# Activation scales taken directly from the row maxima: quantiser multiplier, dequantisation factor and bias inverse redivided between the vector and gpsimd engines

A Trainium2 kernel in raw Bass, reviewed for correctness before it was run.

## The reference

~~~python
import numpy as np
import jax
import jax.numpy as jnp
def _softmax(x, axis=-1):
    return jax.nn.softmax(x, axis=axis)
def _gelu(x):
    return jax.nn.gelu(x, approximate=True)
def _silu(x):
    return jax.nn.silu(x)
def _sigmoid(x):
    return jax.nn.sigmoid(x)
def _layernorm(x, axis=-1, eps=1e-05):
    m = jnp.mean(x, axis=axis, keepdims=True)
    v = jnp.var(x, axis=axis, keepdims=True)
    return (x - m) / jnp.sqrt(v + eps)
def _scatter_add(tgt, idx, src, axis=0):
    return tgt.at[idx].add(src)
def _segment_sum(src, seg, n):
    return jax.ops.segment_sum(src, seg, n)
kernel_name = 'mk_adaln_ffn_d1_seqx_r4_2a9412'
def setup_inputs(seed: int=0):
    np.random.seed(seed)
    _w = jnp.asarray
    def _rec_inputs():
        import jax
        import jax.numpy as jnp
        _rk = jax.random.key(seed)
        x = -0.000125 + 0.9999 * jax.random.normal(jax.random.fold_in(_rk, 1), (2, 1024, 256), jnp.float32)
        _lenS = 1024 - jax.random.randint(jax.random.fold_in(_rk, 7), (2,), 0, max(1, 1024 // 4) + 1, jnp.int32)
        _lenS2 = 1024 - jax.random.randint(jax.random.fold_in(_rk, 8), (2,), 0, max(1, 1024 // 4) + 1, jnp.int32)
        cond_512 = 0.0061147 + 1.02565 * jax.random.normal(jax.random.fold_in(_rk, 11), (2, 128), jnp.float32)
        return (x, cond_512)
    x, cond_512 = _rec_inputs()
    def _L0_cond_setup():
        import jax, jax.numpy as jnp
        import numpy as np
        B, S, D, H, C = (8, 1024, 256, 64, 128)
        INIT_RANGE = 0.01
        key = jax.random.key(seed)
        ks = jax.random.split(key, 6)
        return {'hidden_states': jax.random.normal(ks[0], (B, S, D), dtype=jnp.float32), 'conditions': jax.random.normal(ks[1], (B, C), dtype=jnp.float32), 'down_project': jax.random.normal(ks[2], (D, H), dtype=jnp.float32) * INIT_RANGE, 'down_gamma': jax.random.normal(ks[3], (C, H), dtype=jnp.float32), 'down_beta': jnp.zeros((C, H), dtype=jnp.float32), 'up_project': jax.random.normal(ks[4], (H, D), dtype=jnp.float32) * INIT_RANGE, 'up_gamma': jax.random.normal(ks[5], (C, D), dtype=jnp.float32), 'up_beta': jnp.zeros((C, D), dtype=jnp.float32)}
    _L0_cond_all = _L0_cond_setup()
    _L0_cond_in = {k: v for k, v in _L0_cond_all.items() if k in ('down_project', 'down_gamma', 'down_beta', 'up_project', 'up_gamma', 'up_beta')}
    del _L0_cond_all
    def _L0_ffn_setup():
        import jax, jax.numpy as jnp
        import numpy as np
        EPS = 1e-05
        def rmsnorm(x):
            return x * jax.lax.rsqrt(jnp.mean(x * x, axis=-1, keepdims=True) + EPS)
        def act_quant(x):
            scale = 127.0 / jnp.clip(jnp.max(jnp.abs(x), axis=-1, keepdims=True), 1e-05)
            q = jnp.clip(jnp.round(x * scale), -128.0, 127.0) / scale
            return x + jax.lax.stop_gradient(q - x)
        def weight_quant(w):
            scale = 1.0 / jnp.clip(jnp.mean(jnp.abs(w)), 1e-05)
            q = jnp.clip(jnp.round(w * scale), -1.0, 1.0) / scale
            return w + jax.lax.stop_gradient(q - w)
        def bitlinear(x, w, b):
            xq = act_quant(rmsnorm(x))
            wq = weight_quant(w)
            return jnp.einsum('bsd,fd->bsf', xq, wq) + b
        key = jax.random.key(seed)
        k0, k1, k2 = jax.random.split(key, 3)
        B, S, D, F = (2, 2048, 256, 1024)
        x = jax.random.normal(k0, (B, S, D), dtype=jnp.float32)
        w1 = jax.random.normal(k1, (F, D), dtype=jnp.float32) * (1.0 / np.sqrt(D))
        b1 = jnp.zeros((F,), dtype=jnp.float32)
        w2 = jax.random.normal(k2, (D, F), dtype=jnp.float32) * (1.0 / np.sqrt(F))
        b2 = jnp.zeros((D,), dtype=jnp.float32)
        return {'x': x, 'w1': w1, 'b1': b1, 'w2': w2, 'b2': b2}
    _L0_ffn_all = _L0_ffn_setup()
    _L0_ffn_in = {k: v for k, v in _L0_ffn_all.items() if k in ('w1', 'b1', 'w2', 'b2')}
    del _L0_ffn_all
    return {'x': x, 'cond_512': cond_512, 'L0_cond_down_project': _L0_cond_in['down_project'], 'L0_cond_down_gamma': _L0_cond_in['down_gamma'], 'L0_cond_down_beta': _L0_cond_in['down_beta'], 'L0_cond_up_project': _L0_cond_in['up_project'], 'L0_cond_up_gamma': _L0_cond_in['up_gamma'], 'L0_cond_up_beta': _L0_cond_in['up_beta'], 'L0_ffn_w1': _L0_ffn_in['w1'], 'L0_ffn_b1': _L0_ffn_in['b1'], 'L0_ffn_w2': _L0_ffn_in['w2'], 'L0_ffn_b2': _L0_ffn_in['b2']}
def reference(x, cond_512, L0_cond_down_project, L0_cond_down_gamma, L0_cond_down_beta, L0_cond_up_project, L0_cond_up_gamma, L0_cond_up_beta, L0_ffn_w1, L0_ffn_b1, L0_ffn_w2, L0_ffn_b2):
    import jax
    import jax.numpy as jnp
    def _L0_cond_ref(hidden_states, conditions, down_project, down_gamma, down_beta, up_project, up_gamma, up_beta):
        import jax, jax.numpy as jnp
        import numpy as np
        B, S, D, H, C = (8, 1024, 256, 64, 128)
        INIT_RANGE = 0.01
        dg = conditions @ down_gamma
        db = conditions @ down_beta
        ug = conditions @ up_gamma
        ub = conditions @ up_beta
        w_down = down_project[None, :, :] * dg[:, None, :] + db[:, None, :]
        down = jnp.einsum('bsd,bdh->bsh', hidden_states, w_down)
        act = jax.nn.relu(down)
        w_up = up_project[None, :, :] * ug[:, None, :] + ub[:, None, :]
        up = jnp.einsum('bsh,bhd->bsd', act, w_up)
        return up + hidden_states
    def _L0_ffn_ref(x, w1, b1, w2, b2):
        import jax, jax.numpy as jnp
        import numpy as np
        EPS = 1e-05
        def rmsnorm(x):
            return x * jax.lax.rsqrt(jnp.mean(x * x, axis=-1, keepdims=True) + EPS)
        def act_quant(x):
            scale = 127.0 / jnp.clip(jnp.max(jnp.abs(x), axis=-1, keepdims=True), 1e-05)
            q = jnp.clip(jnp.round(x * scale), -128.0, 127.0) / scale
            return x + jax.lax.stop_gradient(q - x)
        def weight_quant(w):
            scale = 1.0 / jnp.clip(jnp.mean(jnp.abs(w)), 1e-05)
            q = jnp.clip(jnp.round(w * scale), -1.0, 1.0) / scale
            return w + jax.lax.stop_gradient(q - w)
        def bitlinear(x, w, b):
            xq = act_quant(rmsnorm(x))
            wq = weight_quant(w)
            return jnp.einsum('bsd,fd->bsf', xq, wq) + b
        h = bitlinear(x, w1, b1)
        h = jax.nn.gelu(h, approximate=False)
        return bitlinear(h, w2, b2)
    x = x + _L0_ffn_ref(_L0_cond_ref(x, cond_512, L0_cond_down_project, L0_cond_down_gamma, L0_cond_down_beta, L0_cond_up_project, L0_cond_up_gamma, L0_cond_up_beta), L0_ffn_w1, L0_ffn_b1, L0_ffn_w2, L0_ffn_b2)
    return x
_drawn_inputs = setup_inputs
def setup_inputs(seed=0):
    import zlib
    import numpy as np
    out = dict(_drawn_inputs(seed))
    spreads = {'L0_cond_down_beta': (0.0, 0.349),
     'L0_cond_up_beta': (0.0, 0.1),
     'L0_ffn_b1': (0.0, 0.1),
     'L0_ffn_b2': (0.0, 0.1)}
    factors = {'L0_cond_down_project': 8.0,
     'L0_cond_down_gamma': 8.0,
     'L0_cond_up_project': 4.16,
     'L0_cond_up_gamma': 3.907}
    for name, (base, spread) in spreads.items():
        noise = np.random.default_rng([zlib.crc32(name.encode()), seed]).standard_normal(out[name].shape)
        drawn = base * np.exp(spread * noise) if base else spread * noise
        out[name] = jnp.asarray(drawn.astype(out[name].dtype))
    for name, factor in factors.items():
        out[name] = (out[name] * factor).astype(out[name].dtype)
    return out
~~~

## The kernel before

This version passed the check below.

~~~python
import concourse.bass as bass
from concourse import mybir
from contextlib import ExitStack
P = 128
SLOTS = 2
PAIRS = 8
D, H, F = 256, 64, 1024
DK, FK = D // P, F // P
HALF = 512
Q_MAX, EPS, TINY = 127.0, 1e-5, 1e-5
ROUND = 12582912.0
OFFSET = 1536.0
MAGIC = ROUND + 0x6600
FIRST_LOOPED, LAST_LOOPED = 1, PAIRS - 4
def adaln_ffn(nc, x_tok, x_dim, down_pack, up_pack, w1_t, w2_t, b1_rows, b2_rows, out):
    F32, F16, BF16 = mybir.dt.float32, mybir.dt.float16, mybir.dt.bfloat16
    ALU, ACT, AX = mybir.AluOpType, mybir.ActivationFunctionType, mybir.AxisListType
    with ExitStack() as ctx:
        def sb(name, shape, dt=F32):
            return ctx.enter_context(nc.sbuf_tensor(name, shape, dt))
        def pb(name, shape, dt=F32):
            return ctx.enter_context(nc.psum_tensor(name, shape, dt))
        def sem(name):
            return ctx.enter_context(nc.semaphore(name))
        x = sb("x", [P, PAIRS, SLOTS, D])
        xd = sb("xd", [P, PAIRS, DK, SLOTS, P])
        y = sb("y", [P, PAIRS, SLOTS, D])
        g = sb("g", [P, PAIRS, SLOTS, F])
        dpk = sb("dpk", [P, 2 + 2 * H + DK * H])
        upk = sb("upk", [P, 3 * D])
        cond = sb("cond", [P, SLOTS, P])
        wd = sb("wd", [P, SLOTS, DK, H])
        wu_gamma = sb("wu_gamma", [P, D])
        wu = sb("wu", [P, SLOTS, D])
        act = sb("act", [P, PAIRS, P])
        act_now = sb("act_now", [P, P])
        w1 = sb("w1", [P, DK, F])
        w2 = sb("w2", [P, FK, D])
        w1q = sb("w1q", [P, DK, F], F16)
        w2q = sb("w2q", [P, FK, D], F16)
        w2s = sb("w2s", [P, D], F16)
        b1f = sb("b1f", [P, F])
        b2 = sb("b2", [P, D])
        q1 = sb("q1", [P, SLOTS, D])
        q2 = sb("q2", [P, SLOTS, F])
        q1t = sb("q1t", [P, SLOTS, DK, P], F16)
        q2t = sb("q2t", [P, SLOTS, FK, P], F16)
        inv = sb("inv", [P, SLOTS, P], BF16)
        invt = sb("invt", [P, SLOTS, P], BF16)
        junk = sb("junk", [P, SLOTS, F], BF16)
        junk_y = sb("junk_y", [P, SLOTS, D], BF16)
        ident = sb("ident", [P, P], F16)
        identb = sb("identb", [P, P], BF16)
        ones = sb("ones", [P, P])
        round_col = sb("round_col", [P, 1])
        neg_offset = sb("neg_offset", [P, P], F16)
        NS = 2 * SLOTS
        neg_half = sb("neg_half", [P, NS])
        ms = sb("ms", [P, NS])
        mx = sb("mx", [P, PAIRS + 2, NS])
        var = sb("var", [P, NS])
        rms = sb("rms", [P, NS])
        top = sb("top", [P, NS])
        step = sb("step", [P, NS])
        scale = sb("scale", [P, NS])
        m = sb("m", [P, NS])
        ws = sb("ws", [P, NS])
        iws = sb("iws", [P, NS])
        deq = sb("deq", [P, PAIRS + 2, NS])
        rest = sb("rest", [P, 3, SLOTS])
        asum = sb("asum", [P, 4])
        h0 = pb("h0", [P, F])
        h1 = pb("h1", [P, F])
        h_ps = [h0, h1]
        q2t_ps = pb("q2t_ps", [P, FK, P], F16)
        out_ps = pb("out_ps", [P, SLOTS, D])
        up_ps = pb("up_ps", [P, SLOTS, D])
        q1t_ps = pb("q1t_ps", [P, 2 * HALF], F16)
        q1t_view = q1t_ps[:, 0:SLOTS * DK * P].rearrange("p (s k t) -> p s k t", s=SLOTS, k=DK)
        invt_view = q1t_ps[:, HALF:HALF + SLOTS * P].bitcast(BF16).rearrange("p (s t) -> p s t", s=SLOTS)
        dcond_ps = h0[:, 0:SLOTS * 2 * H].rearrange("p (s a n) -> p s a n", s=SLOTS, a=2)
        ucond_ps = h1[:, 0:2 * D]
        wsum_ps = [q1t_ps[:, 0:2].bitcast(F32), up_ps[:, 0, 0:1]]
        q2t_flat = q2t_ps[:, :, :].rearrange("p k t -> p (k t)").bitcast(F32)
        out_flat = out_ps[:, :, :].rearrange("p s n -> p (s n)")
        GROUPS = [(0, 1, h0[:, HALF:HALF + P]), (1, 1, q2t_flat[:, 0:P]), (2, 2, q2t_flat[:, 0:2 * P]),
                  (4, 4, out_flat[:, 0:4 * P])]
        dpk_in, upk_in, w1_in, w2_in = sem("dpk_in"), sem("upk_in"), sem("w1_in"), sem("w2_in")
        b1_zero, b1_in, b2_in = sem("b1_zero"), sem("b1_in"), sem("b2_in")
        x_in = [sem(f"x_in{i}") for i in range(len(GROUPS))]
        xd_in = [sem(f"xd_in{i}") for i in range(len(GROUPS))]
        pool_set, dve_set = sem("pool_set"), sem("dve_set")
        ident_set = sem("ident_set")
        cond_set, dcond_done, ucond_done = sem("cond_set"), sem("dcond_done"), sem("ucond_done")
        wd_scaled, wd_ready, wu_scaled, wu_ready = sem("wd_scaled"), sem("wd_ready"), sem("wu_scaled"), sem("wu_ready")
        down_done, act_ready = sem("down_done"), sem("act_ready")
        asum_act, asum_dve = sem("asum_act"), sem("asum_dve")
        wsum_done, ws_ready, iws_ready = sem("wsum_done"), sem("ws_ready"), sem("iws_ready")
        w_round_act = sem("w_round_act")
        w1_round, w1_low, w1_ready = sem("w1_round"), sem("w1_low"), sem("w1_ready")
        w2_round, w2_low, w2_ready = sem("w2_round"), sem("w2_low"), sem("w2_ready")
        w2s_summed, w2s_ready = sem("w2s_summed"), sem("w2s_ready")
        b1_rest, round_set = sem("b1_rest"), sem("round_set")
        act_copied, up_done, y_ready, xb_ready = sem("act_copied"), sem("up_done"), sem("y_ready"), sem("xb_ready")
        ysq_done, ymax_done = sem("ysq_done"), sem("ymax_done")
        gsq_done, gmax_done = sem("gsq_done"), sem("gmax_done")
        var_done, rms_done, top_done, step_done = sem("var_done"), sem("rms_done"), sem("top_done"), sem("step_done")
        deq_done, scale_done, m_ready = sem("deq_done"), sem("scale_done"), sem("m_ready")
        inv_done, inv_part = sem("inv_done"), sem("inv_part")
        inv_ready = sem("inv_ready")
        q1_ready, q1t_done = sem("q1_ready"), sem("q1t_done")
        q1t_ready, invt_ready = sem("q1t_ready"), sem("invt_ready")
        ffn1_done = [sem(f"ffn1_done{s}") for s in range(SLOTS)]
        gelu_done = [sem(f"gelu_done{s}") for s in range(SLOTS)]
        q2_ready = [sem(f"q2_ready{s}") for s in range(SLOTS)]
        q2t_done = [sem(f"q2t_done{s}") for s in range(SLOTS)]
        q2t_ready = [sem(f"q2t_ready{s}") for s in range(SLOTS)]
        ffn2_done = [sem(f"ffn2_done{s}") for s in range(SLOTS)]
        out_ready, stored = sem("out_ready"), sem("stored")
        passed = sem("passed")
        def exists(k):
            return not isinstance(k, int) or 0 <= k < PAIRS
        def wait(eng, semaphore, count):
            if not isinstance(count, int) or count > 0:
                eng.wait_ge(semaphore, count)
        def apart(eng):
            eng.sem_inc(passed, 1)
        def run(eng, step_of, before=lambda j: None):
            for j in range(-3, FIRST_LOOPED):
                before(j)
                step_of(j)
            before(FIRST_LOOPED)
            with eng.Fori(FIRST_LOOPED, LAST_LOOPED + 1) as j:
                step_of(j)
            for j in range(LAST_LOOPED + 1, PAIRS + 1):
                step_of(j)
        def low_half(words):
            return words.bitcast(F16).rearrange("p (n two) -> p n two", two=2)[:, :, 0]
        def upper_half(words):
            return words.bitcast(BF16).rearrange("p (n two) -> p n two", two=2)[:, :, 1]
        block = ctx.enter_context(nc.Block())
        @block.sync
        def _(sp):
            def load_group(n):
                at, count, _ = GROUPS[n]
                sp.dma_start(xd[:, at:at + count], x_dim[:, at:at + count]).then_inc(xd_in[n], 16)
                sp.dma_start(x[:, at:at + count], x_tok[:, at:at + count]).then_inc(x_in[n], 16)
            sp.dma_start(dpk[:], down_pack).then_inc(dpk_in, 16)
            sp.dma_start(upk[:], up_pack).then_inc(upk_in, 16)
            sp.wait_ge(b1_zero, 1)
            sp.dma_start(b1f[64:67, :], b1_rows).then_inc(b1_in, 16)
            load_group(0)
            sp.dma_start(w1[:], w1_t).then_inc(w1_in, 16)
            load_group(1)
            sp.dma_start(w2[:], w2_t).then_inc(w2_in, 16)
            load_group(2)
            sp.dma_start(b2[:], b2_rows).then_inc(b2_in, 16)
            load_group(3)
            def store(j):
                if exists(j - 1):
                    sp.wait_ge(out_ready, j)
                    sp.dma_start(out[:, j - 1], x[:, j - 1]).then_inc(stored, 16)
            run(sp, store)
            sp.wait_ge(stored, 16 * PAIRS)
        @block.tensor
        def _(pe):
            def conditioning():
                pe.wait_ge(cond_set, 1)
                for s in range(SLOTS):
                    mm = pe.matmul(dcond_ps[:, s].rearrange("p a n -> p (a n)"), cond[:, s, :], dpk[:, 2:2 + 2 * H],
                                   start=True, stop=True)
                mm.then_inc(dcond_done, 1)
                pe.wait_ge(upk_in, 16)
                for s in range(SLOTS):
                    mm = pe.matmul(ucond_ps[H * s:H * (s + 1), :], cond[:, s, 0:H], upk[:, 0:2 * D],
                                   start=True, stop=True)
                mm.then_inc(ucond_done, 1)
            def down(n):
                at, count, bank = GROUPS[n]
                pe.wait_ge(xd_in[n], 16)
                pe.wait_ge(wd_ready, 1)
                for k in range(DK):
                    for s in range(SLOTS):
                        mm = pe.matmul(bank[H * s:H * (s + 1), :], wd[:, s, k, :], xd[:, at:at + count, k, s, :],
                                       start=(k == 0), stop=(k == DK - 1))
                mm.then_inc(down_done, 1)
            def weight_sum(n):
                pe.wait_ge(asum_act, n + 1)
                pe.wait_ge(asum_dve, n + 1)
                for k in range(2):
                    mm = pe.matmul(wsum_ps[n], ones[:, :], asum[:, 2 * n + k:2 * n + k + 1], start=(k == 0), stop=(k == 1))
                mm.then_inc(wsum_done, 1)
            def up(k):
                wait(pe, act_copied, k + 1)
                wait(pe, y_ready, k)
                if isinstance(k, int) and k == 0:
                    pe.wait_ge(wu_ready, 1)
                pe.matmul(up_ps[:, :, :].rearrange("p s n -> p (s n)"), act_now[:, :],
                          wu[:, :, :].rearrange("p s n -> p (s n)"), start=True, stop=True).then_inc(up_done, 1)
            def transpose_q1(k):
                wait(pe, q1_ready, k + 1)
                wait(pe, inv_ready, k + 1)
                wait(pe, q1t_ready, k)
                wait(pe, invt_ready, k)
                for s in range(SLOTS):
                    for c in range(DK):
                        pe.transpose(q1t_view[:, s, c, :], low_half(q1[:, s, P * c:P * (c + 1)]), ident[:, :])
                for s in range(SLOTS):
                    mm = pe.transpose(invt_view[:, s, :], inv[:, s, :], identb[:, :])
                mm.then_inc(q1t_done, 1)
            def first_layer(j, s):
                wait(pe, q1t_ready, j + 1)
                wait(pe, gelu_done[s], j)
                for c in range(DK):
                    if isinstance(j, int) and j == 0:
                        pe.wait_ge(w1_ready, c + 1)
                    for n in range(F // HALF):
                        cols = slice(HALF * n, HALF * (n + 1))
                        pe.matmul(h_ps[s][:, cols], q1t[:, s, c, :], w1q[:, c, cols], start=(c == 0), stop=False)
                if s == 0:
                    wait(pe, invt_ready, j + 1)
                if isinstance(j, int) and j == 0:
                    pe.wait_ge(b1_rest, 2)
                for n in range(F // HALF):
                    cols = slice(HALF * n, HALF * (n + 1))
                    mm = pe.matmul(h_ps[s][:, cols], invt[:, s, :], upper_half(b1f[:, cols]), start=False, stop=True)
                mm.then_inc(ffn1_done[s], 1)
            def transpose_q2(j, s):
                wait(pe, q2_ready[s], j + 1)
                wait(pe, q2t_ready[1 - s], j if s == 0 else j + 1)
                for c in range(FK):
                    mm = pe.transpose(q2t_ps[:, c, :], low_half(q2[:, s, P * c:P * (c + 1)]), ident[:, :])
                mm.then_inc(q2t_done[s], 1)
            def second_layer(j, s):
                wait(pe, q2t_ready[s], j + 1)
                wait(pe, out_ready, j)
                if isinstance(j, int) and j == 0 and s == 0:
                    pe.wait_ge(w2_ready, 2)
                    pe.wait_ge(w2s_ready, 1)
                pe.matmul(out_ps[:, s, :], neg_offset[:, :], w2s[:, :], start=True, stop=False)
                for c in range(FK):
                    mm = pe.matmul(out_ps[:, s, :], q2t[:, s, c, :], w2q[:, c, :], start=False, stop=(c == FK - 1))
                mm.then_inc(ffn2_done[s], 1)
            def before(j):
                if j == -3:
                    pe.wait_ge(dpk_in, 16)
                    conditioning()
                    down(0)
                if j == -2:
                    down(1)
                    weight_sum(0)
            def sum_w2():
                pe.wait_ge(act_ready, 2)
                pe.wait_ge(w2_ready, 2)
                for c in range(FK):
                    mm = pe.matmul(out_ps[:, 0, :], ident[:, :], w2q[:, c, :], start=(c == 0), stop=(c == FK - 1))
                mm.then_inc(w2s_summed, 1)
            def iteration(j):
                if isinstance(j, int) and j in (-1, 0):
                    if j == 0:
                        down(2)
                        pe.wait_ge(y_ready, 2)
                        weight_sum(1)
                        down(3)
                        pe.wait_ge(ws_ready, 2)
                        up(2)
                elif exists(j + 3):
                    up(j + 3)
                if exists(j - 1):
                    transpose_q2(j - 1, 1)
                if exists(j + 1):
                    first_layer(j + 1, 0)
                    first_layer(j + 1, 1)
                if exists(j - 1):
                    second_layer(j - 1, 0)
                if isinstance(j, int) and j == -2:
                    pe.wait_ge(ws_ready, 1)
                    pe.wait_ge(ident_set, 2)
                if isinstance(j, int) and j == 0:
                    up(3)
                    sum_w2()
                if exists(j - 1):
                    second_layer(j - 1, 1)
                if exists(j + 2):
                    transpose_q1(j + 2)
                if exists(j):
                    transpose_q2(j, 0)
            run(pe, iteration, before)
        @block.scalar
        def _(a):
            a.wait_ge(b1_zero, 1)
            for b in range(2):
                a.dma_start(b1f[32 * b:32 * b + 3, :], b1_rows).then_inc(b1_in, 16)
            a.preload_act_table(ACT.Gelu)
            def relu(n):
                at, count, bank = GROUPS[n]
                a.wait_ge(down_done, n + 1)
                if n < 2:
                    wait(a, up_done, n)
                    a.activation(act_now[:, :], bank, ACT.Relu).then_inc(act_copied, 1)
                else:
                    a.activation(act[:, at:at + count, :].rearrange("p i t -> p (i t)"), bank, ACT.Relu)\
                        .then_inc(act_ready, 1)
            def round_weights(n, raw, col):
                a.wait_ge(iws_ready, n + 1)
                a.activation(raw, raw, ACT.Identity, bias=round_col[:, 0:1], scale=iws[:, col:col + 1])\
                    .then_inc(w_round_act, 1)
            def gelu(j, s):
                wait(a, ffn1_done[s], j + 1)
                wait(a, deq_done, j + 1)
                apart(a)
                a.activation(g[:, j, s, :], h_ps[s][:, :], ACT.Gelu, scale=deq[:, j, SLOTS + s:SLOTS + s + 1])\
                    .then_inc(gelu_done[s], 1)
            def square_g(j, s):
                wait(a, gelu_done[s], j + 1)
                wait(a, var_done, j + 2)
                apart(a)
                a.activation(junk[:, s, :], g[:, j, s, :], ACT.Square, scale=F ** -0.5,
                             accum_out=ms[:, s:s + 1]).then_inc(gsq_done, 1)
            def square_y(k):
                wait(a, y_ready, k + 1)
                wait(a, var_done, k)
                apart(a)
                for s in range(SLOTS):
                    last = a.activation(junk_y[:, s, :], y[:, k, s, :], ACT.Square, scale=D ** -0.5,
                                        accum_out=ms[:, SLOTS + s:SLOTS + s + 1])
                last.then_inc(ysq_done, 1)
            def copy_q1t(k):
                wait(a, q1t_done, k + 1)
                wait(a, ffn1_done[1], k)
                a.activation(q1t[:, :, :, :].rearrange("p s k t -> p (s k t)"), q1t_ps[:, 0:SLOTS * DK * P],
                             ACT.Copy, bias=-OFFSET).then_inc(q1t_ready, 1)
                a.activation(invt[:, :, :], invt_view, ACT.Copy).then_inc(invt_ready, 1)
            def copy_q2t(j, s):
                wait(a, q2t_done[s], j + 1)
                wait(a, ffn2_done[s], j)
                a.activation(q2t[:, s].rearrange("p k t -> p (k t)").bitcast(F32), q2t_flat, ACT.Copy)\
                    .then_inc(q2t_ready[s], 1)
            def before(j):
                if j == -3:
                    relu(0)
                if j == -2:
                    a.wait_ge(w1_in, 16)
                    a.activation(junk[:, 0, :], w1[:, 0, :], ACT.Abs, accum_out=asum[:, 0:1]).then_inc(asum_act, 1)
                    square_y(0)
                    relu(1)
                if j == -1:
                    a.wait_ge(round_set, 1)
                    a.wait_ge(asum_dve, 1)
                    round_weights(0, w1[:, 1, :], SLOTS)
                if j == 0:
                    a.wait_ge(w2_in, 16)
                    a.activation(junk[:, 1, :], w2[:, 0:FK // 2].rearrange("p k n -> p (k n)"), ACT.Abs,
                                 accum_out=asum[:, 2:3]).then_inc(asum_act, 1)
                    square_y(1)
            def iteration(j):
                if exists(j):
                    gelu(j, 0)
                    gelu(j, 1)
                if isinstance(j, int) and j == 0:
                    relu(2)
                    copy_q1t(1)
                    a.wait_ge(asum_dve, 2)
                    round_weights(1, w2[:, FK // 2:].rearrange("p k n -> p (k n)"), 0)
                    relu(3)
                    square_g(0, 0)
                if exists(j + 2) and not (isinstance(j, int) and j < 0):
                    square_y(j + 2)
                if exists(j) and not (isinstance(j, int) and j == 0):
                    square_g(j, 0)
                if exists(j - 1):
                    copy_q2t(j - 1, 0)
                if exists(j + 1) and not (isinstance(j, int) and j == 0):
                    copy_q1t(j + 1)
                if exists(j):
                    square_g(j, 1)
                if exists(j - 1):
                    copy_q2t(j - 1, 1)
            run(a, iteration, before)
        @block.vector
        def _(v):
            def conditioned_weights():
                dproj = dpk[:, 2 + 2 * H:].rearrange("p (k n) -> p k n", k=DK)
                v.wait_ge(dcond_done, 1)
                for s in range(SLOTS):
                    v.tensor_tensor(wd[:, s], dproj, dcond_ps[:, s, 0, :].unsqueeze(1).broadcast_to([P, DK, H]),
                                    ALU.mult).then_inc(wd_scaled, 1)
                v.wait_ge(wd_scaled, SLOTS)
                for s in range(SLOTS):
                    last = v.tensor_tensor(wd[:, s], wd[:, s],
                                           dcond_ps[:, s, 1, :].unsqueeze(1).broadcast_to([P, DK, H]), ALU.add)
                last.then_inc(wd_ready, 1)
                v.wait_ge(ucond_done, 1)
                v.tensor_tensor(wu_gamma[:, :], upk[:, 2 * D:], ucond_ps[:, 0:D], ALU.mult).then_inc(wu_scaled, 1)
                v.wait_ge(wu_scaled, 1)
                for s in range(SLOTS):
                    rows = slice(H * s, H * (s + 1))
                    last = v.tensor_tensor(wu[rows, s, :], wu_gamma[rows, :], ucond_ps[rows, D:2 * D], ALU.add)
                last.then_inc(wu_ready, 1)
            def weight_scale(n, cols):
                v.wait_ge(wsum_done, n + 1)
                v.tensor_scalar(ws[:, cols], wsum_ps[n].broadcast_to([P, SLOTS]), 1.0 / (D * F), TINY, ALU.mult, ALU.max)\
                    .then_inc(ws_ready, 1)
                v.wait_ge(ws_ready, n + 1)
                v.reciprocal(iws[:, cols], ws[:, cols]).then_inc(iws_ready, 1)
            def round_weights(n, raw, scale_col, rounded):
                v.wait_ge(iws_ready, n + 1)
                v.tensor_scalar(raw, raw, scale_col, ROUND, ALU.mult, ALU.add).then_inc(rounded, 1)
            def ternary(n, raw, q, rounded, low, ready):
                for k in range(2):
                    v.wait_ge(rounded if k == 0 else w_round_act, 1 if k == 0 else n + 1)
                    v.tensor_scalar(q[k], raw[k], -ROUND, -1.0, ALU.add, ALU.max).then_inc(low, 1)
                for k in range(2):
                    v.wait_ge(low, k + 1)
                    v.tensor_scalar(q[k], q[k], 1.0, None, ALU.min).then_inc(ready, 1)
            def quantise_g(j, s):
                wait(v, m_ready, j + 3)
                wait(v, q2t_done[s], j)
                v.tensor_scalar(q2[:, s, :], g[:, j, s, :], m[:, s:s + 1], MAGIC, ALU.mult, ALU.add)\
                    .then_inc(q2_ready[s], 1)
            def quantise_y(k):
                wait(v, m_ready, k + 1)
                wait(v, q1t_done, k)
                for s in range(SLOTS):
                    last = v.tensor_scalar(q1[:, s, :], y[:, k, s, :], m[:, SLOTS + s:SLOTS + s + 1], MAGIC,
                                           ALU.mult, ALU.add)
                last.then_inc(q1_ready, 1)
            def largest_g(j, s):
                wait(v, gelu_done[s], j + 1)
                apart(v)
                v.tensor_reduce(mx[:, j + 2, s:s + 1], g[:, j, s, :], AX.X, ALU.max, apply_absolute_value=True)\
                    .then_inc(gmax_done, 1)
            def combine(j):
                wait(v, ffn2_done[1], j + 1)
                wait(v, xb_ready, j + 1)
                wait(v, deq_done, j + 3)
                for s in range(SLOTS):
                    last = v.scalar_tensor_tensor(x[:, j, s, :], out_ps[:, s, :], deq[:, j + 2, s:s + 1], x[:, j, s, :],
                                                  ALU.mult, ALU.add)
                last.then_inc(out_ready, 1)
            def add_x(k):
                wait(v, up_done, k + 1)
                v.tensor_tensor(y[:, k], up_ps[:, :, :], x[:, k], ALU.add).then_inc(y_ready, 1)
            def largest_y(k):
                wait(v, y_ready, k + 1)
                apart(v)
                v.tensor_reduce(mx[:, k, SLOTS:NS], y[:, k], AX.X, ALU.max, apply_absolute_value=True)\
                    .then_inc(ymax_done, 1)
            def invert_step(c, cols):
                wait(v, step_done, c + 1)
                wait(v, inv_done, min(c, PAIRS) if isinstance(c, int) else c)
                v.reciprocal(scale[:, cols], step[:, cols]).then_inc(scale_done, 1)
            def multiplier(c, cols):
                wait(v, scale_done, c + 1)
                v.tensor_tensor(m[:, cols], rms[:, cols], scale[:, cols], ALU.mult).then_inc(m_ready, 1)
            def before(j):
                if j == -3:
                    v.memset(b1f[:], 0.0).then_inc(b1_zero, 1)
                    v.memset(wu[:], 0.0)
                    v.memset(round_col[:], ROUND).then_inc(round_set, 1)
                    v.memset(ones[:], 1.0).then_inc(dve_set, 1)
                    v.wait_ge(dpk_in, 16)
                    v.tensor_copy(cond[:, :, :], dpk[:, 0:2].unsqueeze(2).broadcast_to([P, SLOTS, P]))\
                        .then_inc(cond_set, 1)
                    v.wait_ge(upk_in, 16)
                    v.wait_ge(dve_set, 1)
                    conditioned_weights()
                    v.wait_ge(x_in[0], 16)
                if j == -2:
                    largest_y(0)
                    weight_scale(0, slice(SLOTS, NS))
                    round_weights(0, w1[:, 0, :], iws[:, SLOTS:SLOTS + 1], w1_round)
                    invert_step(0, slice(SLOTS, NS))
                    multiplier(0, slice(SLOTS, NS))
                    quantise_y(0)
                    ternary(0, [w1[:, k, :] for k in range(DK)], [w1q[:, k, :] for k in range(DK)],
                            w1_round, w1_low, w1_ready)
                    v.wait_ge(x_in[1], 16)
                if j == -1:
                    v.wait_ge(w2_in, 16)
                    v.tensor_reduce(asum[:, 3:4], w2[:, FK // 2:].rearrange("p k n -> p (k n)"), AX.X, ALU.add,
                                    apply_absolute_value=True).then_inc(asum_dve, 1)
                    invert_step(1, slice(SLOTS, NS))
                    multiplier(1, slice(SLOTS, NS))
                    quantise_y(1)
                if j == 0:
                    w2_halves = [w2[:, k].rearrange("p k n -> p (k n)")
                                 for k in (slice(0, FK // 2), slice(FK // 2, FK))]
                    w2q_halves = [w2q[:, k].rearrange("p k n -> p (k n)")
                                  for k in (slice(0, FK // 2), slice(FK // 2, FK))]
                    round_weights(1, w2_halves[0], iws[:, 0:1], w2_round)
                    v.wait_ge(x_in[2], 16)
                    add_x(2)
                    largest_y(2)
                    ternary(1, w2_halves, w2q_halves, w2_round, w2_low, w2_ready)
                    add_x(3)
                    largest_y(3)
                    v.wait_ge(w2s_summed, 1)
                    v.tensor_copy(w2s[:, :], out_ps[:, 0, :]).then_inc(w2s_ready, 1)
                if j == 1:
                    v.wait_ge(x_in[3], 16)
            def iteration(j):
                cols = slice(0 if exists(j) else SLOTS, NS if exists(j + 2) else SLOTS)
                filling = isinstance(j, int) and j < 0
                if isinstance(j, int) and j in (-3, -2):
                    add_x(j + 3)
                    if j == -3:
                        v.wait_ge(w1_in, 16)
                        v.tensor_reduce(asum[:, 1:2], w1[:, 1, :], AX.X, ALU.add, apply_absolute_value=True)\
                            .then_inc(asum_dve, 1)
                    else:
                        largest_y(j + 3)
                elif not isinstance(j, int) or (j > 0 and exists(j + 3)):
                    add_x(j + 3)
                    largest_y(j + 3)
                if (exists(j) or exists(j + 2)) and not filling:
                    invert_step(j + 2, cols)
                    multiplier(j + 2, cols)
                if exists(j + 2) and not filling:
                    quantise_y(j + 2)
                if exists(j):
                    quantise_g(j, 0)
                    quantise_g(j, 1)
                if exists(j - 1):
                    combine(j - 1)
                if exists(j + 1):
                    largest_g(j + 1, 0)
                    if isinstance(j, int) and j == -1:
                        weight_scale(1, slice(0, SLOTS))
                    largest_g(j + 1, 1)
            run(v, iteration, before)
        @block.gpsimd
        def _(p):
            def copy_act(k):
                wait(p, up_done, k)
                apart(p)
                p.tensor_copy(act_now[:, :], act[:, k, :]).then_inc(act_copied, 1)
            def add_b2(j):
                wait(p, y_ready, j + 1)
                p.tensor_tensor(x[:, j], x[:, j], b2[:, :].unsqueeze(1).broadcast_to([P, SLOTS, D]), ALU.add)\
                    .then_inc(xb_ready, 1)
            def chain(j, cols):
                c = j + 2
                if exists(j):
                    wait(p, gsq_done, SLOTS * j + SLOTS)
                if exists(j + 2):
                    wait(p, ysq_done, j + 3)
                apart(p)
                p.tensor_scalar(var[:, cols], ms[:, cols], EPS, None, ALU.add).then_inc(var_done, 1)
                wait(p, var_done, c + 1)
                wait(p, m_ready, c)
                p.tensor_tensor(rms[:, cols], var[:, cols], neg_half[:, cols], ALU.pow).then_inc(rms_done, 1)
                wait(p, rms_done, c + 1)
                if exists(j):
                    wait(p, gmax_done, SLOTS * j + SLOTS)
                if exists(j + 2):
                    wait(p, ymax_done, j + 3)
                p.tensor_tensor(top[:, cols], rms[:, cols], mx[:, c, cols], ALU.mult).then_inc(top_done, 1)
                wait(p, top_done, c + 1)
                wait(p, scale_done, c)
                apart(p)
                p.tensor_scalar(step[:, cols], top[:, cols], TINY, 1.0 / Q_MAX, ALU.max, ALU.mult)\
                    .then_inc(step_done, 1)
                wait(p, step_done, c + 1)
                if isinstance(j, int) and j == -2:
                    p.wait_ge(ws_ready, 1)
                if isinstance(j, int) and j == 0:
                    p.wait_ge(ws_ready, 2)
                p.tensor_tensor(deq[:, c, cols], step[:, cols], ws[:, cols], ALU.mult).then_inc(deq_done, 1)
            def inverse_parts(k):
                def spread(a):
                    return inv[:, :, :].rearrange("p s (b c) -> p s b c", c=32)[:, :, 0:3, a]
                def wide(column):
                    return column.unsqueeze(2).broadcast_to([P, SLOTS, 3])
                wait(p, scale_done, k + 1)
                if isinstance(k, int) and k == 0:
                    p.wait_ge(iws_ready, 1)
                p.tensor_tensor(rest[:, 0, :], scale[:, SLOTS:NS], iws[:, SLOTS:NS], ALU.mult).then_inc(inv_done, 1)
                wait(p, inv_done, k + 1)
                wait(p, q1t_done, k)
                apart(p)
                p.tensor_copy(spread(0), wide(rest[:, 0, :])).then_inc(inv_part, 1)
                wait(p, inv_part, 3 * k + 1)
                p.tensor_tensor(rest[:, 1, :], rest[:, 0, :], spread(0)[:, :, 0], ALU.subtract).then_inc(inv_part, 1)
                wait(p, inv_part, 3 * k + 2)
                apart(p)
                p.tensor_copy(spread(1), wide(rest[:, 1, :])).then_inc(inv_part, 1)
                wait(p, inv_part, 3 * k + 3)
                p.tensor_tensor(spread(2), wide(rest[:, 1, :]), spread(1), ALU.subtract).then_inc(inv_ready, 1)
            def before(j):
                if j == -3:
                    p.memset(neg_half[:], -0.5)
                    p.memset(neg_offset[:], -OFFSET)
                    p.memset(inv[:], 0.0)
                    p.memset(ident[:], 0.0)
                    p.memset(identb[:], 0.0).then_inc(pool_set, 1)
                    p.wait_ge(pool_set, 1)
                    for i in (ident, identb):
                        p.affine_select(out=i[:, :], in_=i[:, :], compare_op=ALU.not_equal, fill=1.0, base=0,
                                        pattern=[[-1, P]], channel_multiplier=1).then_inc(ident_set, 1)
                    p.wait_ge(b1_in, 48)
                    for n, rows in enumerate((slice(0, 64), slice(0, 32))):
                        if n:
                            p.wait_ge(b1_rest, n)
                        p.tensor_tensor(b1f[rows, :], b1f[rows, :], upper_half(b1f[rows, :]), ALU.subtract)\
                            .then_inc(b1_rest, 1)
                if j == 0:
                    p.wait_ge(act_ready, 1)
                    copy_act(2)
                    p.wait_ge(b2_in, 16)
                if j == 1:
                    p.wait_ge(act_ready, 2)
            def iteration(j):
                cols = slice(0 if exists(j) else SLOTS, NS if exists(j + 2) else SLOTS)
                if isinstance(j, int) and j == 0:
                    copy_act(3)
                    add_b2(0)
                elif not (isinstance(j, int) and j < 0):
                    if exists(j + 3):
                        copy_act(j + 3)
                    if exists(j):
                        add_b2(j)
                if exists(j) or exists(j + 2):
                    chain(j, cols)
                if exists(j + 2):
                    inverse_parts(j + 2)
            run(p, iteration, before)
def kernel(**inputs):
    import numpy as np
    import concourse.bacc as bacc
    from concourse.bass_utils import run_bass_kernel_spmd
    a = {name: np.asarray(value) for name, value in inputs.items()}
    tok = a["x"].reshape(SLOTS, PAIRS, P, D)
    rows = {
        "x_tok": tok.transpose(2, 1, 0, 3),
        "x_dim": tok.reshape(SLOTS, PAIRS, P, DK, P).transpose(4, 1, 3, 0, 2),
        "down_pack": np.concatenate([
            a["cond_512"].T, a["L0_cond_down_gamma"], a["L0_cond_down_beta"],
            a["L0_cond_down_project"].reshape(DK, P, H).transpose(1, 0, 2).reshape(P, DK * H)], axis=1),
        "up_pack": np.concatenate([
            a["L0_cond_up_gamma"], a["L0_cond_up_beta"], np.concatenate([a["L0_cond_up_project"]] * SLOTS)], axis=1),
        "w1_t": a["L0_ffn_w1"].reshape(F, DK, P).transpose(2, 1, 0),
        "w2_t": a["L0_ffn_w2"].reshape(D, FK, P).transpose(2, 1, 0),
        "b1_rows": np.broadcast_to(a["L0_ffn_b1"], (3, F)),
        "b2_rows": np.broadcast_to(a["L0_ffn_b2"], (P, D)),
    }
    nc = bacc.Bacc("TRN2", target_bir_lowering=False, num_devices=1)
    arrays, args = {}, []
    for name, value in rows.items():
        arrays[name] = np.ascontiguousarray(value)
        args.append(nc.dram_tensor(name, value.shape, mybir.dt.float32, kind="ExternalInput").ap())
    args.append(nc.dram_tensor("out", (P, PAIRS, SLOTS, D), mybir.dt.float32, kind="ExternalOutput").ap())
    adaln_ffn(nc, *args)
    got = run_bass_kernel_spmd(nc, [arrays], core_ids=[0]).results[0]["out"]
    return got.transpose(2, 1, 0, 3).reshape(SLOTS, PAIRS * P, D)
~~~

## The change

The quantiser multiplier `rms * 127 / (rms * max)` does not depend on the RMS, so the vector engine now forms `step = max(mx, FLOOR) / 127` and `m = 1 / step` from maxima it computed itself. Quantisation then no longer waits for the gpsimd chain of variance, power and product. The gpsimd engine supplies the RMS only where it is still needed: `deq = rms * step * ws`, and the bias inverse `m * sqrt(var) * iws`, with the root formed as `var * rms`. `FLOOR = TINY * EPS ** 0.5` keeps the division safe for a row of zeros.

~~~diff
--- before.py
+++ after.py
@@ -8,8 +8,9 @@
 DK, FK = D // P, F // P
 HALF = 512
 Q_MAX, EPS, TINY = 127.0, 1e-5, 1e-5
 ROUND = 12582912.0
+FLOOR = TINY * EPS ** 0.5
 OFFSET = 1536.0
 MAGIC = ROUND + 0x6600
 FIRST_LOOPED, LAST_LOOPED = 1, PAIRS - 4
 def adaln_ffn(nc, x_tok, x_dim, down_pack, up_pack, w1_t, w2_t, b1_rows, b2_rows, out):
@@ -61,9 +62,9 @@
         var = sb("var", [P, NS])
         rms = sb("rms", [P, NS])
         top = sb("top", [P, NS])
         step = sb("step", [P, NS])
-        scale = sb("scale", [P, NS])
+        std = sb("std", [P, SLOTS])
         m = sb("m", [P, NS])
         ws = sb("ws", [P, NS])
         iws = sb("iws", [P, NS])
         deq = sb("deq", [P, PAIRS + 2, NS])
@@ -104,9 +105,9 @@
         act_copied, up_done, y_ready, xb_ready = sem("act_copied"), sem("up_done"), sem("y_ready"), sem("xb_ready")
         ysq_done, ymax_done = sem("ysq_done"), sem("ymax_done")
         gsq_done, gmax_done = sem("gsq_done"), sem("gmax_done")
         var_done, rms_done, top_done, step_done = sem("var_done"), sem("rms_done"), sem("top_done"), sem("step_done")
-        deq_done, scale_done, m_ready = sem("deq_done"), sem("scale_done"), sem("m_ready")
+        deq_done, std_done, m_ready = sem("deq_done"), sem("std_done"), sem("m_ready")
         inv_done, inv_part = sem("inv_done"), sem("inv_part")
         inv_ready = sem("inv_ready")
         q1_ready, q1t_done = sem("q1_ready"), sem("q1t_done")
         q1t_ready, invt_ready = sem("q1t_ready"), sem("invt_ready")
@@ -446,14 +447,21 @@
                 apart(v)
                 v.tensor_reduce(mx[:, k, SLOTS:NS], y[:, k], AX.X, ALU.max, apply_absolute_value=True)\
                     .then_inc(ymax_done, 1)
             def invert_step(c, cols):
+                if cols.start < SLOTS:
+                    wait(v, gmax_done, SLOTS * (c - 2) + SLOTS)
+                if cols.stop > SLOTS:
+                    wait(v, ymax_done, c + 1)
+                wait(v, deq_done, c)
+                apart(v)
+                v.tensor_scalar(step[:, cols], mx[:, c, cols], FLOOR, 1.0 / Q_MAX, ALU.max, ALU.mult)\
+                    .then_inc(step_done, 1)
+            def multiplier(c, cols):
                 wait(v, step_done, c + 1)
                 wait(v, inv_done, min(c, PAIRS) if isinstance(c, int) else c)
-                v.reciprocal(scale[:, cols], step[:, cols]).then_inc(scale_done, 1)
-            def multiplier(c, cols):
-                wait(v, scale_done, c + 1)
-                v.tensor_tensor(m[:, cols], rms[:, cols], scale[:, cols], ALU.mult).then_inc(m_ready, 1)
+                apart(v)
+                v.reciprocal(m[:, cols], step[:, cols]).then_inc(m_ready, 1)
             def before(j):
                 if j == -3:
                     v.memset(b1f[:], 0.0).then_inc(b1_zero, 1)
                     v.memset(wu[:], 0.0)
@@ -547,36 +555,32 @@
                     wait(p, ysq_done, j + 3)
                 apart(p)
                 p.tensor_scalar(var[:, cols], ms[:, cols], EPS, None, ALU.add).then_inc(var_done, 1)
                 wait(p, var_done, c + 1)
-                wait(p, m_ready, c)
                 p.tensor_tensor(rms[:, cols], var[:, cols], neg_half[:, cols], ALU.pow).then_inc(rms_done, 1)
                 wait(p, rms_done, c + 1)
-                if exists(j):
-                    wait(p, gmax_done, SLOTS * j + SLOTS)
-                if exists(j + 2):
-                    wait(p, ymax_done, j + 3)
-                p.tensor_tensor(top[:, cols], rms[:, cols], mx[:, c, cols], ALU.mult).then_inc(top_done, 1)
+                wait(p, step_done, c + 1)
+                p.tensor_tensor(top[:, cols], rms[:, cols], step[:, cols], ALU.mult).then_inc(top_done, 1)
                 wait(p, top_done, c + 1)
-                wait(p, scale_done, c)
-                apart(p)
-                p.tensor_scalar(step[:, cols], top[:, cols], TINY, 1.0 / Q_MAX, ALU.max, ALU.mult)\
-                    .then_inc(step_done, 1)
-                wait(p, step_done, c + 1)
                 if isinstance(j, int) and j == -2:
                     p.wait_ge(ws_ready, 1)
                 if isinstance(j, int) and j == 0:
                     p.wait_ge(ws_ready, 2)
-                p.tensor_tensor(deq[:, c, cols], step[:, cols], ws[:, cols], ALU.mult).then_inc(deq_done, 1)
+                p.tensor_tensor(deq[:, c, cols], top[:, cols], ws[:, cols], ALU.mult).then_inc(deq_done, 1)
             def inverse_parts(k):
                 def spread(a):
                     return inv[:, :, :].rearrange("p s (b c) -> p s b c", c=32)[:, :, 0:3, a]
                 def wide(column):
                     return column.unsqueeze(2).broadcast_to([P, SLOTS, 3])
-                wait(p, scale_done, k + 1)
                 if isinstance(k, int) and k == 0:
                     p.wait_ge(iws_ready, 1)
-                p.tensor_tensor(rest[:, 0, :], scale[:, SLOTS:NS], iws[:, SLOTS:NS], ALU.mult).then_inc(inv_done, 1)
+                p.tensor_tensor(std[:, :], var[:, SLOTS:NS], rms[:, SLOTS:NS], ALU.mult).then_inc(std_done, 1)
+                wait(p, std_done, 2 * k + 1)
+                p.tensor_tensor(std[:, :], std[:, :], iws[:, SLOTS:NS], ALU.mult).then_inc(std_done, 1)
+                wait(p, std_done, 2 * k + 2)
+                wait(p, m_ready, k + 1)
+                apart(p)
+                p.tensor_tensor(rest[:, 0, :], m[:, SLOTS:NS], std[:, :], ALU.mult).then_inc(inv_done, 1)
                 wait(p, inv_done, k + 1)
                 wait(p, q1t_done, k)
                 apart(p)
                 p.tensor_copy(spread(0), wide(rest[:, 0, :])).then_inc(inv_part, 1)
~~~

## The check

The check is the build for the chip, then a run in the instruction-level simulator with its race detector on. The run must end, and the outputs must be finite and agree with the reference within bounds. The ways it can end:

A. it passes
B. a data race: two accesses to the same memory (SBUF, PSUM or DRAM) that nothing orders, a PSUM bank conflict among them
C. a semaphore race: a wait that different increments can meet, or an increment or clear that is not ordered with a wait and can change what the wait sees
D. deadlock or hang: instructions wait on each other for ever, whether the build finds the cycle, the simulator stops, or the run times out
E. NaN or inf turns up in an output or on the way
F. wrong values: finite, but they differ from the reference by more than the check allows
G. a read of memory that was never written or still holds another tile's data, or an access out of bounds
H. the build refuses the kernel: no space, an operand or instruction that the hardware rules do not allow, or a check of the builder such as low-precision accumulation
I. the chip stops the program with an error

## The review, before the run

Pair indices are c = j + 2. Gpsimd runs `chain` for c = 0..9 and `inverse_parts` for k = 0..7. Loop trips are j = 1..4; the rest is unrolled.

**`step` (greatest change: writer moved from gpsimd to vector).** Readers are the reciprocal on vector and `top` on gpsimd, each behind `step_done >= c + 1`. Before overwriting, vector does `wait(v, deq_done, c)`. Deq c-1 is issued only after `wait(p, top_done, c + 1)` at its own c, so `deq_done >= c` proves the previous `top` has read `step`. The previous reciprocal is covered by the `m_ready` wait in the quantisers. Safe.

**`top`.** It is now read by the deq product, and gpsimd never waits on `deq_done` itself. The next write of `top` waits for `step_done` of the next c, and vector raises that only after seeing the previous deq. The order holds transitively.

**`m`.** Gpsimd reads it in `rest` behind `m_ready >= k + 1`. Vector overwrites it after `inv_done >= min(c, PAIRS)`, so the previous `rest` is complete. For c = 8 and 9 the bound stays at 8, which equals the eight increments. Quantiser reads are earlier on the same engine, with a wait on a later vector instruction's `step_done` between them and the overwrite.

**`rms`, `var`, `std`.** Vector no longer reads `rms`, so dropping `wait(p, m_ready, c)` is sound. `std` reads `var` and `rms` after `var_done` and `rms_done` were waited in the same trip. Counts 2k+1 and 2k+2 match two increments per k. `inv_done >= k + 1` is waited before `std` is written again, and `std_done` and `top_done` close the `var` and `rms` reads.

**`mx`.** It has its own slot for each c and is now used by vector alone. The gmax wait is 2(c-2)+2 = 2j+2, exactly what `largest_g(0..j)` gives. The ymax wait is c+1, and `largest_y` runs in order 0, 1, 2, and so on. For c = 0 and 1 only the y columns are read; for c = 8 and 9 only the g columns. No unwritten column is read.

**Deadlock.** `chain(j)` now needs vector's trip j, which first runs `add_x(j+3)`. That needs `up(j+3)`, hence `copy_act(j+3)`, which gpsimd issues before `chain(j)`. The rest comes from trip j-1.

At j = 0, vector stalls on `w2s_summed`. PE reaches `sum_w2` through `up(2)`, `first_layer(1)` and `up(3)`, which need `inverse_parts(1)` and `copy_act(3)` but not `chain(0)`. At c = 0 the `deq_done` and `inv_done` waits vanish. At c = 1 they ask for 1 each, supplied by trip -2. No cycle.

**Ordering lost when vector stopped waiting for the current chain.** Vector's reused outputs have their own guards: `q1` by `q1t_done`, `q2` by `q2t_done`, `x` by `xb_ready`. `y` is fresh for each pair. The weight rounding still follows `asum_act` through the PE sum. PSUM users and their waits are unchanged.

**Build.** No use of `scale` or `scale_done` as a tile or semaphore remains. One semaphore replaces another and SBUF use does not grow. Register counts such as `2 * k + 1` and index `mx[:, c, cols]` have precedents in `3 * k + 1` and `largest_y`. `passed` is never waited on. All operands start at partition 0 and are fp32.

**Numerics.** `m` is 127/max with fewer roundings than before. `deq` and the bias inverse equal the old formulas away from the floor, since `var * var**-0.5` is the root. `FLOOR` is about 3.2e-8, far below these row maxima. A rounding tie may flip one quantum, as was already possible.

Least trusted place: the transitive protection of `step` and `top` through `deq_done`, followed by extra register expressions in the vector loop.

Chances: A 88, B 4, C 1, D 2, E 0.5, F 2, G 0.5, H 2, I 0.

Forecast: A.

## The result

The version passed the check. It also gave the right result on a Trainium2 chip.

## Why

The version passed the check and was right on a chip. No run with a wait left out is shown, so the slips below come from reading and were not run.

**`step`, whose writer moved to the vector engine.** Vector overwrites it behind `wait(v, deq_done, c)`. `deq_done >= c` means the dequantisation product of index c-1 has finished. Gpsimd issues that product only after its own top_done wait for c-1, so the read of `step` by `top` is over. The reader's side is `wait(p, step_done, c + 1)`.

The count is exact. With the wait left out, vector could, at c = 1, 7, 8 and 9, write `step` for c while `top` for c-1 still reads it. For c = 2 to 6 the `up_done` wait of an `add_x` before that write also orders the read, because gpsimd issues the matching `copy_act` after its `top_done` wait for c-1.

With `c + 1` instead, both engines would stop. Vector would wait for the deq product of index c before issuing `step` for c. In gpsimd's code that product stands after `wait(p, step_done, c + 1)`, which needs that same `step`.

**`top`.** Gpsimd never waits for its own `deq_done`; the next write of `top` is ordered by its `var_done` and `rms_done` waits, whose increments come from gpsimd instructions issued after the deq product of c-1, and also by a chain through vector. The deq product of c-1 raises `deq_done`, vector sees it and raises `step_done` for c, and gpsimd waits for that before the next `top`.

**`m`, now read across engines.** Gpsimd's `rest` product reads it behind `wait(p, m_ready, k + 1)`. Vector overwrites it behind `wait(v, inv_done, min(c, PAIRS) if isinstance(c, int) else c)`.

There are ten indices c, 0 to 9, but only eight `inv_done` increments, k = 0 to 7. At c = 8 the bound is 8 and at c = 9 it stays 8. Without the `min`, c = 9 would ask for a ninth increment that nothing supplies.

**`rms`, `var` and `std`.** The removed `wait(p, m_ready, c)` protected vector's read of `rms`, which is gone with the old product. The new gpsimd readers are closed by `top_done`, by `std_done` at 2k+1 and 2k+2, and by `inv_done >= k + 1`, before any of the three is written again.

**Inputs of the earlier quantisation.** The old chain on gpsimd waited for the maxima; vector's own reads of `g` and `y` are ordered, as before, by its `gelu_done` and `y_ready` waits in `largest_g` and `largest_y`. The change takes the waits for the maxima to vector: `wait(v, gmax_done, SLOTS * (c - 2) + SLOTS)` and `wait(v, ymax_done, c + 1)`. At c = 2 the first asks for 2, which `largest_g(0, 0)` and `largest_g(0, 1)` supply in trip -1. For c = 0 and 1 only the y columns are taken, and for c = 8 and 9 only the g columns, so no unwritten part of `mx` is read.

**Numerics.** The multiplier is 127 / mx because `rms` cancels. `var * rms` is the square root of `var`, so `m * std * iws` equals the old `scale * iws`.

The new floor also agrees with the old one. A row's maximum is at least the root of its mean square, so `rms * mx` below 1e-5 requires a mean square below about 1e-15. There `rms` is practically `EPS ** -0.5`, and the old threshold on `mx` is `TINY * EPS ** 0.5`, which is `FLOOR`. Putting plain `TINY` under `mx` would have moved the threshold by a factor of about 316, though these inputs may never come near it.

The evidence does not settle whether any time was gained, how near the output error is to the bound, or whether any row ever reaches the floor.

## On a chip

A simulator pass leaves open the real timing between engines, and the one chip run reported as right does not cover every timing. The Trainium skill's page "VectorE: DVE Perf Modes" reports that a per-partition statistic used as the next vector instruction's scalar is read stale when no semaphore stands between; here the code waits on `step_done` before the reciprocal and on `m_ready` before the quantisers.

## The review in hindsight

The forecast was right. The deciding step was the count on `step`: "`deq_done >= c` proves the previous `top` has read `step`", followed by the remark that the next `top` is ordered after the previous deq product through vector's `step_done`. The bound of 8 on `inv_done` for c = 8 and 9, and the walk through trip 0 around `w2s_summed`, closed the two likely places for a hang.

Two points were thinner than they could have been. Under lost ordering the review does not name what orders the quantisers' reads of `g`; these are ordered by vector's own `gelu_done` waits in `largest_g`, and the reads of `y` by its `y_ready` waits in `largest_y`, which the change leaves alone. On the floor it relied on the row maxima being large. A short bound shows that the new floor equals the old one at the threshold, which needs no assumption about the data.

## What to carry to other kernels

When a small buffer's writer moves to another engine, recount both directions: the new reader's wait, and the wait that keeps the new writer from overtaking the old read. A wait that protects a second buffer only through another engine deserves to be written out with indices, because one count less can give a race and one more can give a deadlock. When a wait is deleted, list every read and write it ordered, and find the line that orders each of them now. When a clamp moves across a division, derive the new threshold from the old one.
